# A change to a kernel

A Trainium2 kernel in Tile for eight cores. Each change is traced through the code before it is run; then its result is given, and at the end why.

## The inputs

From the reference program:

~~~python
kernel_name = 'mk_conv_preact_d2_conv_nhwc1024_r4_c8eeff'
~~~

The reference program's inputs, by name, type and shape, before any split over the cores:

~~~text
x: bfloat16 [32, 16, 16, 256]
L0_conv_Wq: bfloat16 [256, 256]
L0_conv_Wk: bfloat16 [256, 256]
L0_conv_Wv: bfloat16 [256, 256]
L0_conv_bv: bfloat16 [256]
L0_conv_Wo: bfloat16 [256, 256]
L0_conv_bo: bfloat16 [256]
L0_conv_logit_scale: bfloat16 [16, 1, 1]
L0_conv_cpb_w1: bfloat16 [128, 2]
L0_conv_cpb_b1: bfloat16 [128]
L0_conv_cpb_w2: bfloat16 [16, 128]
L1_conv_w_qkv0: bfloat16 [256, 768]
L1_conv_w_out0: bfloat16 [256, 256]
L1_conv_w_qkv1: bfloat16 [256, 768]
L1_conv_w_out1: bfloat16 [256, 256]
~~~

## The kernel

This version passes the check below. Lines that stand in the diff are not repeated here, as marked.

~~~python
# ... lines 1 to 4 stand in the diff
import concourse.bass as bass
F32 = mybir.dt.float32
BF = mybir.dt.bfloat16
# ... lines 8 to 14 stand in the diff
    p = np.arange(128)
    cols = {}
    parts = []
    n = 0
    def add(name, a):
        nonlocal n
        full = np.zeros((128, a.shape[1]), np.float32)
        full[: a.shape[0]] = a
# ... lines 23 to 35 stand in the diff
        for j in range(32):
            ss[:, ch, j] = (j % 16) == ch * 8 + p // 16
    add("ss", ss.reshape(128, 64))
    bd = ((p[:, None] % 32) // 16 == np.arange(32)[None, :] // 16) / 16.0
    add("bd", bd)
    vm = np.zeros((128, 2, 256))
    for s in range(2):
        vm[:, s, :] = (((p // 16) % 2) == s)[:, None]
    add("vm", vm.reshape(128, 512))
    m = np.zeros((16, 16), np.int32)
    cnt = 0
    for hs in ((0, -8), (-8, -4), (-4, None)):
        for ws in ((0, -8), (-8, -4), (-4, None)):
            m[hs[0] : hs[1], ws[0] : ws[1]] = cnt
            cnt += 1
    m = m.reshape(2, 8, 2, 8).transpose(0, 2, 1, 3).reshape(2, 2, 64)
    wm = np.zeros((2, 64, 2, 64))
    for t in range(2):
        for ww in range(2):
            wm[ww, :, t, :] = m[t, ww][:, None] == m[t, ww][None, :]
    add("wm", wm.reshape(128, 128))
    bi = np.zeros((64, 2, 2, 128))
    hc = p // 16
    for ch in range(2):
        for par in range(2):
            for j in range(32):
                bi[j, ch, par] = (hc + ch * 8 == j % 16) & (hc % 2 == par)
# ... lines 63 to 70 stand in the diff
    mk = np.zeros((128, 2))
    mk[:16, 0] = 1
    mk[16:32, 1] = 1
    cf = np.concatenate([G, f, mk], 1).astype(np.float32)
    return cb, cols, cf
def kernel(tc, ins, outs):
    nc = tc.nc
    out = outs[0]
    x = ins["x"]
# ... lines 80 to 86 stand in the diff
        wk = es.enter_context(tc.sbuf_pool(name="wk", bufs=3))
        sm = es.enter_context(tc.sbuf_pool(name="sm", bufs=8))
        ps = es.enter_context(tc.psum_pool(name="ps", bufs=4))
        pS = es.enter_context(tc.psum_pool(name="pS", bufs=1))
        nc.scalar.preload_act_table_set("natural_log_exp_and_others")
# ... lines 92 to 112 stand in the diff
        nc.gpsimd.dma_start(out=b1[:], in_=ins["L0_conv_cpb_b1"].rearrange("(p o) -> p o", o=1))
        w2 = const.tile([16, 128], BF, name="w2")
# ... lines 115 to 133 stand in the diff
            return cb[:, o : o + n]
        ident, P1, P2 = C("ident"), C("P1"), C("P2")
        ssm = C("ss").rearrange("p (c j) -> p c j", c=2)
        bd = C("bd")
# ... lines 138 to 146 stand in the diff
            for k in range(2):
                for a in range(2):
                    nc.tensor.transpose(pt[:, k, a * 128 : (a + 1) * 128], w4[:, i, a, k * 128 : (k + 1) * 128], ident)
            if i % 2:
# ... lines 151 to 172 stand in the diff
            nc.vector.tensor_copy(w2T[:], w2p[:])
# ... lines 174 to 181 stand in the diff
                    rn, cn = n // 8, n % 8
# ... lines 183 to 231 stand in the diff
                    nc.tensor.transpose(
# ... lines 233 to 270 stand in the diff
                for mch in range(2):
                    for k in range(2):
                        nc.tensor.matmul(
# ... lines 274 to 309 stand in the diff
                    nc.tensor.matmul(prq[:, a, :], bi[0:16, c, a, :], r[0:16, :], start=True, stop=True, tile_position=(0, 0))
# ... lines 311 to 318 stand in the diff
                            nc.tensor.matmul(
                                S[g][w * 64 : w * 64 + 64, t, c],
                                kh[g * 32 : g * 32 + 32, c, o : o + 64],
                                qh[g * 32 : g * 32 + 32, c, :, o : o + 64],
                                start=True,
                                stop=True,
                                tile_position=(g * 32, w * 64),
                            )
            yield
            P = wk.tile([128, 4, 2, 2, 2, 64], BF, name="P")
            for g in range(4):
# ... lines 330 to 336 stand in the diff
            for t in range(2):
                po = ps.tile([128, 16, 17], F32, name="po", tag="mm")
                for g in range(4):
                    for c in range(2):
                        for a in range(2):
                            h = c * 8 + g * 2 + a
                            for w in range(2):
                                sl = slice(w * 64, w * 64 + 64)
                                nc.tensor.matmul(
                                    po[sl, h, :],
                                    P[sl, g, t, c, a, :],
                                    va[sl, t, h, :],
                                    start=True,
                                    stop=True,
                                    tile_position=(w * 64, w * 64),
                                )
                rec = sm.tile([128, 16, 1], F32, name="rec")
                nc.vector.reciprocal(rec[:], po[:, :, 16:17])
                nc.vector.tensor_mul(
                    osb[:, t, :].rearrange("p (h e) -> p h e", h=16), po[:, :, 0:16], rec[:].to_broadcast([128, 16, 16])
                )
            yield
            pT = ps.tile([128, 2, 256], BF, name="pT", tag="mm")
            for t in range(2):
# ... lines 361 to 436 stand in the diff
                                for cg in range(4):
# ... lines 438 to 445 stand in the diff
                                    )
                oT = wk.tile([128, 2, 256], BF, name=f"oT1_{br}")
                if br == 0:
                    nc.scalar.copy(
                        oT[:].rearrange("p k (i j) -> p k i j", j=16), pO[:].rearrange("p k (j i) -> p k i j", j=16)
# ... lines 451 to 466 stand in the diff
            yield from layer1(b, x1)
            inc = cc.remote_dma_broadcast_einops(
                every[:, b], o_all[:, b].rearrange("p t c -> p (t c)"), remote_sem=cc.sems[b], repeat="R p f -> S p R f"
            )
            cc.wait_inc(cc.sems[b], inc, acquire=[every[:, b]])
            ev = every[:, b].rearrange("p r (t c) -> p t r c", t=2)
            nc.sync.dma_start(out=ov[b, 64:192], in_=ev[:, 0])
            nc.sync.dma_start(out=ov[b, 192:256], in_=ev[0:64, 1])
            nc.sync.dma_start(out=ov[b, 0:64], in_=ev[64:128, 1])
            yield
        def setup():
            for i in range(3):
                weight_T(i)
                yield
            yield from setup_E()
            weight_T(3)
            yield
            setup_c()
        with tc.collective(replica_groups=[list(range(8))], shared_outs=[every[:]], sems=NI) as cc:
            gens = [(0, setup())] + [(b * SKEW, image(b)) for b in range(NI)]
            tick = 0
            while gens:
                for st, g in list(gens):
                    if tick >= st:
                        try:
                            next(g)
                        except StopIteration:
                            gens.remove((st, g))
                tick += 1
~~~

## The check

Each version is built for the chip and then run in the instruction-level simulator with its race detector on. The run must end, and the outputs must be finite and agree with the reference within bounds. A version can fail by a data race, a semaphore race, a deadlock, NaN or inf, wrong values, a read of memory that it has not written, or a refusal by the build. The simulator fills memory that was never written with NaN and refuses most reads of bytes that still belong to an earlier tile. Tile gives a tile its slot at its first write; tiles of one tag take their slots in the order in which the code first writes them, while other ready work may be reordered; a deadlock over slots is found when the kernel is built.

## Change 1, to the kernel above

~~~diff
--- before.py
+++ after.py
@@ -1,4 +1,5 @@
 import math
+from contextlib import ExitStack
 import numpy as np
 import ml_dtypes
 from concourse import mybir
@@ -8,7 +9,7 @@
 AF = mybir.ActivationFunctionType
 ALU = mybir.AluOpType
 NI = 4
-SKEW = 6
+SKEW = 4
 def input_shard_spec():
     return {"x": (("core_a", "core_b", "hbm"), None, None, None)}
 def _consts():
@@ -23,13 +24,13 @@
         cols[name] = (n, a.shape[1])
         n += a.shape[1]
         parts.append(full)
-    add("ident", np.eye(128))
     q = np.arange(128)
     w, r, c = q // 64, (q // 8) % 8, q % 8
     src = r * 16 + (8 * w + c + 4) % 16
     P1 = np.zeros((128, 128))
     P1[src, q] = 1
     add("P1", P1)
+    add("ident", np.eye(128))
     add("P2", P1.T)
     ss = np.zeros((128, 2, 32))
     for ch in range(2):
@@ -63,8 +64,10 @@
         for j in range(16):
             bi[32 + j, ch, 0] = hc + ch * 8 == j
     add("bi", bi.reshape(64, 512))
+    add("one2", np.ones((2, 128)))
     cb = np.concatenate(parts, 1).astype(ml_dtypes.bfloat16)
-    G = (p[:, None] // 8 == p[None, :] // 8) / 8.0
+    grp = (p[:, None] // 8 == p[None, :] // 8).astype(np.float32)
+    G = np.concatenate([grp / 16.0, grp / (16.0 * 128)], 1)
     v = np.arange(7, -8, -1, dtype=np.float32) / 7 * 8.0
     f = np.sign(v) * np.log2(np.abs(v) + 1.0) / 3.0
     f = np.broadcast_to(f, (128, 15))
@@ -80,7 +83,6 @@
     cb_np, cols, cf_np = _consts()
     cb_d = nc.inline_tensor(cb_np, name="cb_tab")
     cf_d = nc.inline_tensor(cf_np, name="cf_tab")
-    from contextlib import ExitStack
     with ExitStack() as es:
         const = es.enter_context(tc.sbuf_pool(name="const", bufs=1))
         big = es.enter_context(tc.sbuf_pool(name="big", bufs=1))
@@ -92,21 +94,22 @@
         x_sb = const.tile([128, NI, 2, 256], BF, name="x_sb")
         cb = const.tile([128, cb_np.shape[1]], BF, name="cb")
         cf = const.tile([128, cf_np.shape[1]], F32, name="cf")
-        xf = [x[b].rearrange("h w c -> (h w) c") for b in range(NI)]
-        def load_x(b, e1, e2):
-            e1.dma_start(out=x_sb[:, b, 0, :], in_=xf[b][64:192, :])
-            e2.dma_start(out=x_sb[0:64, b, 1, :], in_=xf[b][192:256, :])
-            e2.dma_start(out=x_sb[64:128, b, 1, :], in_=xf[b][0:64, :])
-        load_x(0, nc.sync, nc.scalar)
-        nc.sync.dma_start(out=cb[:, 0:384], in_=cb_d[:, 0:384])
-        nc.scalar.dma_start(out=cf[:], in_=cf_d[:, :])
         w4 = const.tile([128, 4, 2, 256], BF, name="w4")
+        xf = x.rearrange("b h w c -> (h w) b c")
+        def load_x(b0, b1, e1, e2, e3):
+            e1.dma_start(out=x_sb[:, b0:b1, 0, :], in_=xf[64:192, b0:b1])
+            e2.dma_start(out=x_sb[0:64, b0:b1, 1, :], in_=xf[192:256, b0:b1])
+            e3.dma_start(out=x_sb[64:128, b0:b1, 1, :], in_=xf[0:64, b0:b1])
         def load_w(i, eng):
             nm = ["Wq", "Wk", "Wv", "Wo"][i]
             eng.dma_start(out=w4[:, i, :, :], in_=ins["L0_conv_" + nm].rearrange("(a p) i -> p a i", p=128))
-        load_w(0, nc.sync)
+        nc.gpsimd.dma_start(out=cb[:, 0:128], in_=cb_d[:, 0:128])
+        load_x(0, 1, nc.sync, nc.scalar, nc.sync)
+        load_w(0, nc.scalar)
+        nc.sync.dma_start(out=cb[:, 128:384], in_=cb_d[:, 128:384])
+        nc.sync.dma_start(out=cf[:], in_=cf_d[:, :])
         load_w(1, nc.scalar)
-        load_w(2, nc.sync)
+        load_x(1, NI, nc.sync, nc.sync, nc.sync)
         w1 = const.tile([128, 2], BF, name="w1")
         nc.gpsimd.dma_start(out=w1[:], in_=ins["L0_conv_cpb_w1"][:, :])
         b1 = const.tile([128, 1], BF, name="b1")
@@ -115,19 +118,18 @@
         nc.gpsimd.dma_start(out=w2[:], in_=ins["L0_conv_cpb_w2"][:, :])
         ls = const.tile([16, 1], BF, name="ls")
         nc.gpsimd.dma_start(out=ls[0:16, :], in_=ins["L0_conv_logit_scale"].rearrange("h a b -> h (a b)"))
-        load_x(1, nc.sync, nc.sync)
+        load_w(2, nc.scalar)
         nc.sync.dma_start(out=cb[:, 384:], in_=cb_d[:, 384:])
         load_w(3, nc.sync)
         bv = const.tile([128, 2], BF, name="bv")
         nc.gpsimd.dma_start(out=bv[:], in_=ins["L0_conv_bv"].rearrange("(c p) -> p c", p=128))
         bo = const.tile([1, 256], BF, name="bo")
         nc.gpsimd.dma_start(out=bo[:], in_=ins["L0_conv_bo"].rearrange("(o c) -> o c", o=1))
-        for b in range(2, NI):
-            load_x(b, nc.sync, nc.sync)
         wqkv = const.tile([128, 2, 2, 768], BF, name="wqkv")
         wout = const.tile([128, 2, 2, 256], BF, name="wout")
         for i in range(2):
             nc.sync.dma_start(out=wqkv[:, i, :, :], in_=ins[f"L1_conv_w_qkv{i}"].rearrange("(k p) o -> p k o", p=128))
+        for i in range(2):
             nc.sync.dma_start(out=wout[:, i, :, :], in_=ins[f"L1_conv_w_out{i}"].rearrange("(k p) o -> p k o", p=128))
         def C(name):
             o, n = cols[name]
@@ -138,9 +140,15 @@
         vm = C("vm").rearrange("p (s c) -> p s c", s=2)
         wm = C("wm").rearrange("p (t n) -> p t n", t=2)
         bi = C("bi").rearrange("p (c a n) -> p c a n", c=2, a=2)
-        G = cf[:, 0:128]
-        f15 = cf[:, 128:143]
-        mk = cf[:, 143:145]
+        one2 = C("one2")
+        G1, G2 = cf[:, 0:128], cf[:, 128:256]
+        f15 = cf[:, 256:271]
+        epsb = const.tile([128, 1], F32, name="epsb")
+        nc.vector.memset(epsb[:], 1e-5)
+        m8 = const.tile([128, 1], F32, name="m8")
+        nc.vector.memset(m8[:], -8.0)
+        lsf = const.tile([64, 1], F32, name="lsf")
+        nc.vector.memset(lsf[:], 8.0 * math.log(2.0))
         wT = const.tile([128, 2, 4, 256], BF, name="wT")
         def weight_T(i):
             pt = ps.tile([128, 2, 256], BF, name="pt", tag="mm")
@@ -151,22 +159,25 @@
                 nc.scalar.copy(wT[:, :, i, :], pt[:])
             else:
                 nc.vector.tensor_copy(wT[:, :, i, :], pt[:])
-        E = const.tile([128, 4, 2, 2, 2, 64], BF, name="E")
+        E = const.tile([128, 4, 2, 4, 64], BF, name="E")
         def setup_E():
             w1f = const.tile([128, 3], F32, name="w1f")
-            nc.vector.tensor_copy(w1f[:, 0:2], w1[:])
-            nc.vector.tensor_copy(w1f[:, 2:3], b1[:])
+            nc.gpsimd.tensor_copy(w1f[:, 0:2], w1[:])
+            nc.gpsimd.tensor_copy(w1f[:, 2:3], b1[:])
+            nc.vector.tensor_scalar(
+                lsf[0:16, :], ls[:], math.log(100.0), 8.0 * math.log(2.0), op0=ALU.min, op1=ALU.add
+            )
             pre = const.tile([128, 15, 15], F32, name="pre")
             pre2 = const.tile([128, 15, 15], F32, name="pre2")
-            nc.vector.tensor_scalar(
+            nc.gpsimd.tensor_scalar(
                 pre[:], f15.unsqueeze(2).to_broadcast([128, 15, 15]), w1f[:, 0:1], w1f[:, 2:3], op0=ALU.mult, op1=ALU.add
             )
-            nc.vector.scalar_tensor_tensor(
+            nc.gpsimd.scalar_tensor_tensor(
                 pre2[:], f15.unsqueeze(1).to_broadcast([128, 15, 15]), w1f[:, 1:2], pre[:], op0=ALU.mult, op1=ALU.add
             )
             hT = const.tile([128, 8, 15, 8], BF, name="hT")
             for cn in range(8):
-                nc.gpsimd.tensor_scalar_max(hT[:, cn], pre2[:, :, 7 - cn : 15 - cn], 0.0)
+                (nc.gpsimd if cn % 2 else nc.vector).tensor_scalar_max(hT[:, cn], pre2[:, :, 7 - cn : 15 - cn], 0.0)
             w2p = ps.tile([128, 16], BF, name="w2p", tag="mm")
             nc.tensor.transpose(w2p[:], w2[:], ident[0:16, 0:16])
             w2T = const.tile([128, 16], BF, name="w2T")
@@ -174,8 +185,6 @@
             yield
             th = const.tile([128, 16, 64], F32, name="th")
             for half in range(2):
-                if half:
-                    yield
                 pb = ps.tile([128, 32, 16], F32, name="pb", tag="mm")
                 for nn in range(32):
                     n = half * 32 + nn
@@ -183,49 +192,43 @@
                     lt = hT[:, cn, 7 - rn : 15 - rn, :].rearrange("p a b -> p (a b)")
                     for w in range(2):
                         nc.tensor.matmul(pb[w * 64 : w * 64 + 64, nn, :], lt, w2T[:], start=True, stop=True)
-                nc.vector.tensor_scalar_max(
-                    th[:, :, half * 32 : half * 32 + 32], pb[:].rearrange("p n h -> p h n"), -40.0
-                )
-            nc.scalar.activation(th[:], th[:], AF.Exp, scale=-1.0)
-            nc.scalar.activation(th[:], th[:], AF.Ln, bias=1.0)
-            nc.scalar.activation(th[:], th[:], AF.Exp, scale=-1.0)
-            yield
-            e0 = const.tile([128, 16, 64], BF, name="e0")
-            m8 = const.tile([128, 1], F32, name="m8")
-            nc.vector.memset(m8[:], -8.0)
-            nc.scalar.activation(e0[:], th[:], AF.Exp, scale=16.0, bias=m8[:])
-            yield
-            for g in range(4):
-                src = e0[:].rearrange("p (c g a) n -> p g c a n", c=2, g=4)[:, g]
-                for t in range(2):
-                    for c in range(2):
-                        nc.gpsimd.tensor_tensor(
-                            E[:, g, t, c], src[:, c], wm[:, t].unsqueeze(1).to_broadcast([128, 2, 64]), op=ALU.mult
-                        )
-            yield
-        lsf = const.tile([64, 1], F32, name="lsf")
-        nc.vector.memset(lsf[:], 8.0 * math.log(2.0))
-        nc.vector.tensor_scalar(
-            lsf[0:16, :], ls[:], math.log(100.0), 8.0 * math.log(2.0), op0=ALU.min, op1=ALU.add
-        )
-        call = const.tile([128, 256], F32, name="call")
+                for c in range(2):
+                    nc.vector.tensor_scalar_max(
+                        th[:].rearrange("p (g c a) n -> p c g a n", g=4, c=2)[:, c, :, :, half * 32 : half * 32 + 32],
+                        pb[:].rearrange("p n (c g a) -> p c g a n", c=2, g=4)[:, c],
+                        -40.0,
+                    )
+                yield
+            thf = th[:].rearrange("p h n -> p (h n)")
+            nc.scalar.activation(thf, thf, AF.Exp, scale=-1.0)
+            nc.scalar.activation(thf, thf, AF.Ln, bias=1.0)
+            nc.scalar.activation(thf, thf, AF.Exp, scale=-1.0)
+            e0 = const.tile([128, 4, 4, 64], BF, name="e0")
+            nc.scalar.activation(e0[:].rearrange("p g c n -> p (g c n)"), thf, AF.Exp, scale=16.0, bias=m8[:])
+            yield
+            for t in range(2):
+                for g in range(4):
+                    nc.vector.tensor_tensor(
+                        E[:, g, t], e0[:, g], wm[:, t].unsqueeze(1).to_broadcast([128, 4, 64]), op=ALU.mult
+                    )
+            yield
+        c2 = const.tile([2, 256], BF, name="c2")
         def setup_c():
             cp = ps.tile([1, 256], F32, name="cp", tag="mm")
             for k in range(2):
                 nc.tensor.matmul(cp[:], bv[:, k : k + 1], wT[:, k, 3, :], start=(k == 0), stop=(k == 1))
             crow = const.tile([1, 256], F32, name="crow")
             nc.vector.tensor_add(crow[:], cp[:], bo[:])
-            ones1 = const.tile([1, 128], F32, name="ones1")
-            nc.vector.memset(ones1[:], 1.0)
-            cbp = ps.tile([128, 256], F32, name="cbp", tag="mm")
-            nc.tensor.matmul(cbp[:], ones1[:], crow[:], start=True, stop=True)
-            nc.vector.tensor_copy(call[:], cbp[:])
-        vaug = [const.tile([128, 2, 16, 17], BF, name=f"vaug{i}") for i in range(4)]
+            nc.vector.tensor_copy(c2[0:1, :], crow[:])
+            clo = const.tile([1, 256], BF, name="clo")
+            nc.vector.tensor_sub(clo[:], crow[:], c2[0:1, :])
+            nc.sync.dma_start(out=c2[1:2, :], in_=clo[:])
+        vaug = [const.tile([128, 2, 16, 17], BF, name=f"vaug{i}") for i in range(3)]
         for v in vaug:
             nc.gpsimd.memset(v[:], 1.0)
         every = big.tile([128, NI, 8, 512], BF, name="every")
         o_all = big.tile([128, NI, 2, 256], BF, name="o_all")
-        def group_norm_T(src_tok, perm, eps, tag):
+        def group_norm_T(src_tok, perm, tag):
             pt = ps.tile([128, 2, 256], BF, name="pt2", tag="mm")
             for k in range(2):
                 for t in range(2):
@@ -233,38 +236,37 @@
                         pt[:, k, t * 128 : (t + 1) * 128], src_tok[:, t, k * 128 : (k + 1) * 128], perm
                     )
             xT = wk.tile([128, 2, 256], BF, name="xT" + tag)
-            nc.scalar.copy(xT[:], pt[:])
-            yield
-            st = sm.tile([128, 2, 6], F32, name="st")
-            ag = sm.tile([128, 2, 2], F32, name="ag")
+            nc.vector.tensor_copy(xT[:], pt[:])
+            yield
+            st = sm.tile([128, 2, 2, 3], F32, name="st")
             for k in range(2):
-                nc.vector.bn_stats(st[:, k, :], xT[:, k, :])
-            for k in range(2):
-                nc.vector.bn_aggr(ag[:, k, :], st[:, k, :])
-            sv = sm.tile([128, 2, 2], F32, name="sv")
-            nc.vector.tensor_mul(sv[:, :, 1], ag[:, :, 0], ag[:, :, 0])
-            nc.vector.tensor_add(sv[:, :, 1], sv[:, :, 1], ag[:, :, 1])
-            nc.vector.tensor_copy(sv[:, :, 0], ag[:, :, 0])
+                nc.vector.bn_stats(st[:, k].rearrange("p a b -> p (a b)"), xT[:, k, :])
+            nc.vector.tensor_mul(st[:, :, :, 0], st[:, :, :, 1], st[:, :, :, 1])
             gp = ps.tile([128, 2, 2], F32, name="gp", tag="mm")
-            nc.tensor.matmul(gp[:].rearrange("p a b -> p (a b)"), G, sv[:].rearrange("p a b -> p (a b)"), start=True, stop=True)
-            yield
-            gs = sm.tile([128, 2, 2], F32, name="gs")
-            nc.vector.tensor_copy(gs[:], gp[:])
-            ab = sm.tile([128, 2, 2], F32, name="ab")
+            nc.tensor.matmul(gp[:, 0], G1, st[:, :, 0, 1], start=True, stop=False)
+            nc.tensor.matmul(gp[:, 0], G1, st[:, :, 1, 1], start=False, stop=True)
+            nc.tensor.matmul(gp[:, 1], G1, st[:, :, 0, 0], start=True, stop=False)
+            nc.tensor.matmul(gp[:, 1], G1, st[:, :, 1, 0], start=False, stop=False)
+            nc.tensor.matmul(gp[:, 1], G2, st[:, :, 0, 2], start=False, stop=False)
+            nc.tensor.matmul(gp[:, 1], G2, st[:, :, 1, 2], start=False, stop=True)
+            yield
+            mm = sm.tile([128, 2], F32, name="mm_")
             m2 = sm.tile([128, 2], F32, name="m2")
-            nc.vector.tensor_mul(m2[:], gs[:, :, 0], gs[:, :, 0])
-            nc.vector.tensor_sub(m2[:], gs[:, :, 1], m2[:])
-            nc.vector.tensor_scalar_add(m2[:], m2[:], eps)
-            nc.scalar.activation(m2[:], m2[:], AF.Ln)
-            nc.scalar.activation(ab[:, :, 0], m2[:], AF.Exp, scale=-0.5)
-            nc.vector.scalar_tensor_tensor(ab[:, :, 1], gs[:, :, 0], -1.0, ab[:, :, 0], op0=ALU.mult, op1=ALU.mult)
+            a = sm.tile([128, 2], F32, name="a")
+            nc.scalar.copy(mm[:], gp[:, 0])
+            nc.scalar.square(m2[:], gp[:, 0])
+            nc.vector.tensor_sub(m2[:], gp[:, 1], m2[:])
+            nc.scalar.activation(m2[:], m2[:], AF.Ln, bias=epsb[:])
+            nc.scalar.activation(a[:], m2[:], AF.Exp, scale=-0.5)
             xn = wk.tile([128, 2, 256], BF, name="xn" + tag)
             for k in range(2):
-                nc.vector.tensor_scalar(xn[:, k, :], xT[:, k, :], ab[:, k, 0:1], ab[:, k, 1:2], op0=ALU.mult, op1=ALU.add)
+                nc.vector.tensor_scalar(
+                    xn[:, k, :], xT[:, k, :], mm[:, k : k + 1], a[:, k : k + 1], op0=ALU.subtract, op1=ALU.mult
+                )
             yield
             return xn
         def layer0(b):
-            xn = yield from group_norm_T(x_sb[:, b], P1, 1e-5, "0")
+            xn = yield from group_norm_T(x_sb[:, b], P1, "0")
             qk = wk.tile([128, 2, 2, 256], BF, name="qk")
             for i in range(2):
                 pq = ps.tile([128, 2, 256], F32, name="pq", tag="mm")
@@ -274,36 +276,35 @@
                             pq[:, mch, :], wT[:, k, i, mch * 128 : (mch + 1) * 128], xn[:, k, :], start=(k == 0), stop=(k == 1)
                         )
                 nc.scalar.copy(qk[:, i], pq[:])
-            yield
-            va = vaug[b]
+            sq = wk.tile([128, 2, 2, 256], BF, name="sq")
+            for i in range(2):
+                nc.gpsimd.tensor_mul(sq[:, i], qk[:, i], qk[:, i])
+            yield
+            va = vaug[b % 3]
             pv = ps.tile([128, 2, 256], F32, name="pv", tag="mm")
             for t in range(2):
                 for k in range(2):
                     nc.tensor.matmul(
                         pv[:, t, :], xn[:, k, t * 128 : (t + 1) * 128], wT[:, k, 2, :], start=(k == 0), stop=(k == 1)
                     )
-            nc.vector.tensor_copy(va[:, :, :, 0:16], pv[:].rearrange("p t (h e) -> p t h e", h=16))
-            yield
-            sq = wk.tile([128, 2, 2, 256], BF, name="sq")
-            nc.gpsimd.tensor_mul(sq[:], qk[:], qk[:])
+            nc.scalar.copy(va[:, :, :, 0:16], pv[:].rearrange("p t (h e) -> p t h e", h=16))
+            yield
             pss = ps.tile([64, 256], F32, name="pss", tag="mm")
             for i in range(2):
                 for k in range(2):
                     nc.tensor.matmul(pss[i * 32 : i * 32 + 32, :], ssm[:, k, :], sq[:, i, k, :], start=(k == 0), stop=(k == 1))
             r = wk.tile([64, 256], BF, name="r")
-            yield
             rl = wk.tile([64, 256], F32, name="rl")
             nc.vector.tensor_scalar_max(rl[:], pss[:], 1e-24)
             nc.scalar.activation(rl[:], rl[:], AF.Ln, scale=65536.0)
             nc.scalar.activation(r[:], rl[:], AF.Exp, scale=-0.5, bias=lsf[:])
+            yield
             qh = wk.tile([128, 2, 2, 256], BF, name="qh")
             kh = wk.tile([128, 2, 256], BF, name="kh")
-            yield
             prk = ps.tile([128, 2, 256], F32, name="prk", tag="mm")
             for c in range(2):
                 nc.tensor.matmul(prk[:, c, :], bi[32:48, c, 0, :], r[32:48, :], start=True, stop=True, tile_position=(32, 0))
             nc.vector.tensor_mul(kh[:], qk[:, 1], prk[:])
-            yield
             for c in range(2):
                 prq = ps.tile([128, 2, 256], F32, name="prq", tag="mm")
                 for a in range(2):
@@ -311,8 +312,8 @@
                 nc.vector.tensor_mul(qh[:, c], qk[:, 0, c, :].unsqueeze(1).to_broadcast([128, 2, 256]), prq[:])
             yield
             S = [pS.tile([128, 2, 2, 2, 64], F32, name=f"S{g}") for g in range(4)]
-            for t in range(2):
-                for c in range(2):
+            for c in range(2):
+                for t in range(2):
                     for w in range(2):
                         o = t * 128 + w * 64
                         for g in range(4):
@@ -330,7 +331,7 @@
                 pe = wk.tile([128, 512], BF, name="pe")
                 nc.scalar.activation(pe[:], S[g][:].rearrange("p t c a n -> p (t c a n)"), AF.Exp)
                 nc.vector.tensor_mul(
-                    P[:, g].rearrange("p t c a n -> p (t c a n)"), pe[:], E[:, g].rearrange("p t c a n -> p (t c a n)")
+                    P[:, g].rearrange("p t c a n -> p (t c a n)"), pe[:], E[:, g].rearrange("p t c n -> p (t c n)")
                 )
             yield
             osb = wk.tile([128, 2, 256], BF, name="osb")
@@ -361,76 +362,79 @@
                 for k in range(2):
                     nc.tensor.transpose(pT[:, k, t * 128 : (t + 1) * 128], osb[:, t, k * 128 : (k + 1) * 128], P2)
             oT = wk.tile([128, 2, 256], BF, name="oT")
-            nc.scalar.copy(oT[:], pT[:])
-            yield
-            xc = wk.tile([128, 2, 256], F32, name="xc")
-            nc.gpsimd.tensor_tensor(xc[:], x_sb[:, b], call[:].unsqueeze(1).to_broadcast([128, 2, 256]), op=ALU.add)
+            nc.vector.tensor_copy(oT[:], pT[:])
+            yield
             pz = ps.tile([128, 2, 256], F32, name="pz", tag="mm")
             for t in range(2):
+                nc.tensor.matmul(pz[:, t, :], ident, x_sb[:, b, t, :], start=True, stop=False)
+                nc.tensor.matmul(pz[:, t, :], one2[0:2, :], c2[:], start=False, stop=False)
                 for k in range(2):
                     nc.tensor.matmul(
-                        pz[:, t, :], oT[:, k, t * 128 : (t + 1) * 128], wT[:, k, 3, :], start=(k == 0), stop=(k == 1)
-                    )
-            yield
+                        pz[:, t, :], oT[:, k, t * 128 : (t + 1) * 128], wT[:, k, 3, :], start=False, stop=(k == 1)
+                    )
             x1 = wk.tile([128, 2, 256], BF, name="x1")
-            nc.vector.tensor_add(x1[:], pz[:], xc[:])
+            nc.scalar.copy(x1[:], pz[:])
+            yield
             return x1
         def layer1(b, x1):
-            xr = yield from group_norm_T(x1, ident, 1e-5, "1")
+            xr = yield from group_norm_T(x1, ident, "1")
             xcl = wk.tile([128, 2, 256], BF, name="xcl")
             nc.gpsimd.tensor_copy(
                 xcl[:].rearrange("p k (j i) -> p k j i", j=16), xr[:].rearrange("p k (i j) -> p k j i", j=16)
             )
-            yield
-            oTs = []
-            for br in range(2):
-                xn = xcl if br == 0 else xr
-                qT = wk.tile([128, 2, 256], BF, name="qT")
+            order = [(1, xr), (0, xcl)]
+            qT = wk.tile([128, 2, 2, 256], BF, name="qT")
+            kv = wk.tile([128, 2, 2, 512], BF, name="kv")
+            ve = wk.tile([128, 2, 2, 2, 256], BF, name="ve")
+            for br, xn in order:
+                for t in range(2):
+                    pk = ps.tile([128, 512], F32, name="pk", tag="mm")
+                    for k in range(2):
+                        nc.tensor.matmul(
+                            pk[:], xn[:, k, t * 128 : (t + 1) * 128], wqkv[:, br, k, 256:768], start=(k == 0), stop=(k == 1)
+                        )
+                    nc.scalar.copy(kv[:, br, t, :], pk[:])
+                    (nc.gpsimd if t else nc.vector).tensor_mul(
+                        ve[:, br, t], kv[:, br, t, 256:512].unsqueeze(1).to_broadcast([128, 2, 256]), vm
+                    )
+                yield
                 pq = ps.tile([128, 2, 256], F32, name="pq1", tag="mm")
                 for mch in range(2):
                     for k in range(2):
                         nc.tensor.matmul(
                             pq[:, mch, :], wqkv[:, br, k, mch * 128 : (mch + 1) * 128], xn[:, k, :], start=(k == 0), stop=(k == 1)
                         )
-                nc.scalar.copy(qT[:], pq[:])
+                nc.scalar.copy(qT[:, br], pq[:])
                 yield
-                kv = wk.tile([128, 2, 512], BF, name="kv")
-                ve = wk.tile([128, 2, 2, 256], BF, name="ve")
-                for t in range(2):
-                    pk = ps.tile([128, 512], F32, name="pk", tag="mm")
-                    for k in range(2):
-                        nc.tensor.matmul(
-                            pk[:], xn[:, k, t * 128 : (t + 1) * 128], wqkv[:, br, k, 256:768], start=(k == 0), stop=(k == 1)
-                        )
-                    nc.scalar.copy(kv[:, t, :], pk[:])
-                    nc.vector.tensor_mul(ve[:, t], kv[:, t, 256:512].unsqueeze(1).to_broadcast([128, 2, 256]), vm)
-                yield
-                M = [pS.tile([128, 2, 2, 2, 32], F32, name=f"M{g}", tag=f"S{g}") for g in range(4)]
+            M = [pS.tile([128, 2, 2, 2, 2, 32], F32, name=f"M{g}", tag=f"S{g}") for g in range(4)]
+            for br, xn in order:
                 for t in range(2):
                     for c in range(2):
                         for cg in range(4):
                             co = c * 128 + cg * 32
                             for g in range(4):
                                 nc.tensor.matmul(
-                                    M[g][cg * 32 : cg * 32 + 32, t, c],
-                                    kv[g * 32 : g * 32 + 32, t, co : co + 32],
-                                    ve[g * 32 : g * 32 + 32, t, :, co : co + 32],
+                                    M[g][cg * 32 : cg * 32 + 32, br, t, c],
+                                    kv[g * 32 : g * 32 + 32, br, t, co : co + 32],
+                                    ve[g * 32 : g * 32 + 32, br, t, :, co : co + 32],
                                     start=True,
                                     stop=True,
                                     tile_position=(g * 32, cg * 32),
                                 )
-                yield
-                Ms = wk.tile([128, 4, 2, 2, 2, 32], BF, name="Ms")
+            yield
+            Ms = wk.tile([128, 4, 2, 2, 2, 2, 32], BF, name="Ms")
+            for g in range(4):
+                nc.vector.tensor_mul(
+                    Ms[:, g].rearrange("p b t c s e -> p (b t c s) e"),
+                    M[g][:].rearrange("p b t c s e -> p (b t c s) e"),
+                    bd.unsqueeze(1).to_broadcast([128, 16, 32]),
+                )
+            yield
+            oTs = [None, None]
+            for br, xn in order:
+                pO = ps.tile([128, 2, 256], F32, name="pO", tag="mm")
                 for g in range(4):
-                    nc.vector.tensor_mul(
-                        Ms[:, g].rearrange("p t c s e -> p (t c s) e"),
-                        M[g][:].rearrange("p t c s e -> p (t c s) e"),
-                        bd.unsqueeze(1).to_broadcast([128, 8, 32]),
-                    )
-                yield
-                pO = ps.tile([128, 2, 256], F32, name="pO", tag="mm")
-                for t in range(2):
-                    for g in range(4):
+                    for t in range(2):
                         for s in range(2):
                             o = t * 128 + g * 32 + s * 16
                             for c in range(2):
@@ -438,8 +442,8 @@
                                     sl = slice(cg * 32, cg * 32 + 32)
                                     nc.tensor.matmul(
                                         pO[sl, c, o : o + 16],
-                                        Ms[sl, g, t, c, s, :],
-                                        qT[sl, c, o : o + 16],
+                                        Ms[sl, g, br, t, c, s, :],
+                                        qT[sl, br, c, o : o + 16],
                                         start=True,
                                         stop=True,
                                         tile_position=(cg * 32, cg * 32),
@@ -451,16 +455,16 @@
                     )
                 else:
                     nc.scalar.copy(oT[:], pO[:])
-                oTs.append(oT)
+                oTs[br] = oT
                 yield
-            yield
             py = ps.tile([128, 2, 256], F32, name="py", tag="mm")
             for t in range(2):
-                for j, (br, k) in enumerate([(0, 0), (0, 1), (1, 0), (1, 1)]):
+                nc.tensor.matmul(py[:, t, :], ident, x1[:, t, :], start=True, stop=False)
+                for j, (br, k) in enumerate([(1, 0), (1, 1), (0, 0), (0, 1)]):
                     nc.tensor.matmul(
-                        py[:, t, :], oTs[br][:, k, t * 128 : (t + 1) * 128], wout[:, br, k, :], start=(j == 0), stop=(j == 3)
-                    )
-            nc.vector.tensor_add(o_all[:, b], py[:], x1[:])
+                        py[:, t, :], oTs[br][:, k, t * 128 : (t + 1) * 128], wout[:, br, k, :], start=False, stop=(j == 3)
+                    )
+            nc.scalar.copy(o_all[:, b], py[:])
         ov = out.rearrange("(r b) h w c -> b (h w) r c", b=NI)
         def image(b):
             x1 = yield from layer0(b)
~~~

### Trace

1. The hunks in order.
 - Import move; SKEW 6 to 4.
 - `_consts`: P1 is now columns 0:128 and ident 128:256, "one2" is added last, and G becomes two 128-column blocks.
 - Loads: x batched by image, cb split at 128 and 384, weights on other queues.
 - Constants: epsb, m8, lsf, G1/G2, one2; `mk` goes.
 - setup_E: some work moves to gpsimd; th is head-permuted; E is [128,4,2,4,64].
 - setup_c: c2 as a bf16 high/low pair replaces `call`. vaug goes from 4 to 3.
 - group_norm_T: statistics through six matmuls into gp.
 - layer0: yields moved, sq split, va on scalar, S loop reordered, residual and bias inside pz.
 - layer1: both branches share qT, kv, ve, M, Ms; residual inside py.

2. Constants. P1, ident and P2 fill 384 columns. `cb[:, 0:128]`, `cb[:, 128:384]` and `cb[:, 384:]` cover the table without a gap. cf is 256 + 15 + 2 columns, so `cf[:, 256:271]` is f. `add("one2", np.ones((2, 128)))` pads to 128 rows, and rows 0:2 are read.

3. x loads. `xf[64:192, 1:4]` is [128,3,256], and so is `x_sb[:, 1:4, 0, :]`. The two 64-row pieces fill t=1. Images 0 and 1:4 are all loaded.

4. Does any reader get traced before its writer? Calls of setup: 0, 1, 2 weight_T; 3 w2T; 4 and 5 the two halves; 6 e0; 7 E; 8 weight_T(3); 9 setup_c. Calls of image 0, which follows setup within each tick: 0–2 norm, 3 qk, 4 pv, 5 pss, 6 qh/kh, 7 S, 8 P, 9 po, 10 pT, 11 pz. wT 0 and 1 exist by tick 1 before call 3; wT 2 by tick 2 before call 4. lsf is updated at tick 3 before call 5. E is written at tick 7 before call 8. wT 3 (tick 8) and c2 (tick 9) precede call 11. No read comes early, and later images only read later.

5. Head order in E. th row is g*4 + c*2 + a, from `"p (g c a) n -> p c g a n"`. pb's head is c*8 + g*2 + a. e0 [g, (c a), n] has the same flat order as `thf`. `E[:, g, t]` is [128,4,64], and flattening `t c n` gives 512 in the order t, c, a, n of S[g]. The values line up. Both halves write th before the exponentials.

6. gpsimd operands. w1f, pre, pre2, hT, sq and half of ve are all in SBUF; every PSUM read is on vector or scalar. `scalar_tensor_tensor` on gpsimd has SBUF operands and a [P,1] fp32 scalar; the Trainium skill does not say whether that engine takes this opcode. It is the one operand choice left on builder behaviour.

7. Norm statistics. `bn_stats` fills six values, taken as two triples: count, mean, count times variance, for even and odd elements. `tensor_mul(st[:, :, :, 0], ...)` replaces the count by mean squared. Each triple covers 128 of 256 elements and a group has 8 channels, so 16 triples: G1 divides by 16 and G2 by 16·128. gp[:,1] is then the mean of mean² plus variance, and subtracting mean² gives the group variance. The skill pages do not give the triple layout, but both divisors fit it exactly.

8. Does the second `start=True` in gp damage gp[:,0]? The Trainium skill's PSUM page says `first_mm` clears written-bits over the bank but leaves data. gp[:,0] has received both of its matmuls by then, so nothing is lost. The four matmuls of gp[:,1] follow with no start in between. Shapes: st[:, :, 0, 1] is [128,2], output [128,2].

9. Norm tail. `tensor_sub(m2, gp[:, 1], m2)` has one PSUM input. Ln takes the epsb bias, which is memset in program order before. `(xT - mm) * a` is the normalisation.

10. c2. c2. Vector writes row 0 and clo, and a DMA moves clo into row 1. Row 1 is therefore written, and Tile orders the matmul after both. In pz each t runs ident, one2, two projections; start only on the first, and t=0 is complete before t=1 clears bits.

11. Shared M. 2·2·2·2·32 fp32 = 512 words, one bank, so four "mm" plus four S tags make 8 banks. Each matmul writes [32,2,32] at (br,t,c) and quadrant cg; the loops cover all 16 blocks of 32 before Ms reads. Row tile g writes only bank M[g], so no two row tiles meet in a bank. In pO, row tile cg writes only quadrant cg. Indices in Ms, qT, kv and ve all carry br, and `oTs[br]` with `wout[:, br, k, :]` match despite the reversed order.

12. Slot order under SKEW 4. Image calls go on: 12–14 norm, 15–18 kv and q, 19 M, 20 Ms, 21–22 pO, 23 py. Image 0's M and image 3's S both fall at tick 19, image 0 first. S3 waits for Ms0, which depends only on M0. No cycle.

13. Tightest wk tile: x1, written at call 11 and last read at call 23. Image 3 needs image 0's slot at tick 11+12 = 23. In that tick image 0's py is traced before image 3's pz, and py0 also takes its "mm" slot before pz3. The x1_3 copy waits for py0 and py0 waits for nothing of image 3 that is traced after it. This closes with no tick to spare.

14. vaug: image 3 rewrites vaug[0] at tick 16, image 0 reads it at tick 9; column 16 stays 1.0. qT lives from call 16 to 22, under the 12-tick reuse distance. gp spans one yield, and its readers need no PE work, so its slot is freed.

15. Space. wk names sum to 38,400 bytes, times 3 is 115,200; every and o_all 36,864; const about 45,500; sm about 2,000. That is near 199 kB of about 212,800, so it fits.

16. py accumulates ident·x1 and four branch terms, start only on ident; the scalar copy into o_all precedes the broadcast. The per-image semaphores are untouched.

17. Forecast: a pass. The riskiest new access is the x1 slot shared by images 0 and 3, closed by image 0's `py` being traced before image 3's `x1` copy. What remains open is builder acceptance of the gpsimd opcode in step 6.

Verdict before the run: it passes the check (chance of passing: 80 in 100).

### Result

The version was refused by the build.

~~~text
ValueError: I-223: Engine Pool is invalid for TensorScalarPtr instruction. Must be DVE. A scalar_tensor_tensor runs only on the Vector engine (DVE), and the compiler refuses the program. Use nc.vector.scalar_tensor_tensor
~~~

## Trying a fix

Step 6 left this open: whether gpsimd takes `scalar_tensor_tensor`. Message I-223 answers it: Engine Pool is invalid for the TensorScalarPtr instruction, which must be on DVE. The only printed call on gpsimd is the one that writes `pre2` in `setup_E`, moved there by change 1; vector has to issue it again.

~~~diff
--- before.py
+++ after.py
@@ -173,5 +173,5 @@
                 pre[:], f15.unsqueeze(2).to_broadcast([128, 15, 15]), w1f[:, 0:1], w1f[:, 2:3], op0=ALU.mult, op1=ALU.add
             )
-            nc.gpsimd.scalar_tensor_tensor(
+            nc.vector.scalar_tensor_tensor(
                 pre2[:], f15.unsqueeze(1).to_broadcast([128, 15, 15]), w1f[:, 1:2], pre[:], op0=ALU.mult, op1=ALU.add
             )
~~~

The kernel before the change issued this same call on vector, with the same operands, and passed. `w1f` and `pre` now come from gpsimd, and Tile orders the vector read after them; no byte or slot count changes. The refusal may have hidden a second one: the gpsimd `tensor_scalar` with two per-partition scalars, the shared PSUM tags, the SBUF total near its limit, or the statistics layout from `bn_stats`. Chance of passing: 77 in 100.

The patched version passed the check.

The run confirms the engine rule, and that the gpsimd `tensor_scalar`, the shared PSUM tags, the space total and the statistics layout, the forecast's open risks, pass this check; it does not test any hunk alone, and the patched version was not run on a chip. The patch cures the fault. It gives up one part of the change, `pre2` computed on gpsimd. No other printed call needs mending.

## Why change 1 failed

The deciding rule comes from the message: legality goes by opcode and engine, and this opcode has one legal engine. The operands play no part, since `f15`, `w1f[:, 1:2]`, `pre` and `pre2` are all fp32 in SBUF.

The neighbouring `nc.gpsimd.tensor_scalar` takes `w1f[:, 0:1]` and `w1f[:, 2:3]` as per-partition scalars and passes, so the refused form is the one with a scalar and two tensors. Before the change, issuing the call on `nc.vector` protected it.

On a chip. The build refuses this version, so no program exists and nothing reaches a chip.

The trace in hindsight. Step 6 reached the line and left its acceptance by the builder open. Step 17 kept that point open, yet its forecast of a pass was false; the verdict gave it 80 in 100, and the access that step 17 named as riskiest, the x1 slot, was sound.

The printed code offered a warning but no proof. The kernel before the change already used gpsimd for `tensor_scalar_max`, `tensor_tensor` and `tensor_mul`, while its printed `scalar_tensor_tensor` calls, in `setup_E` and in `group_norm_T`, were on `nc.vector`. So the move put this opcode on an engine where no printed line had placed it. Only knowledge of the builder's engine rule settles the case.

A recount of three other numbers agrees: wk is 38,400 bytes per set, the divisors of gp fit, and image 3's `pz` and image 0's `py` both fall at tick 23. None of them bears on the refusal, and the patched version passes with all of them unchanged.

To carry over. When a change moves an instruction from `nc.vector` to `nc.gpsimd`, check the opcode itself against what Pool accepts, apart from the operands: `scalar_tensor_tensor` is refused there, while `tensor_scalar` with two pointer scalars is built.
